# A change to a kernel

A Trainium2 kernel in raw Bass. Each change is traced through the code before it is run; then its result is given, and at the end why.

## The inputs

The reference program's inputs, by name, type and shape:

~~~text
x: float32 [1, 256, 512]
ctx_2048: float32 [1, 4096, 512]
L0_xattn_wq: float32 [512, 2048]
L0_xattn_wk: float32 [512, 512]
L0_xattn_wv: float32 [512, 512]
L0_xattn_wo: float32 [2048, 512]
L0_xattn_wk_ctx: float32 [512, 512]
L0_xattn_wv_ctx: float32 [512, 512]
L0_xattn_q_norm_w: float32 [128]
L0_xattn_k_norm_w: float32 [128]
L0_attn_W_in: float32 [2320, 512]
L0_attn_conv_w: float32 [1280, 4]
L0_attn_conv_b: float32 [1280]
L0_attn_dt_bias: float32 [16]
L0_attn_A_log: float32 [16]
L0_attn_D: float32 [16]
L0_attn_norm_weight: float32 [1024]
L0_attn_W_out: float32 [512, 1024]
L0_ffn_gate_w: float32 [512, 32]
L0_ffn_wg: float32 [32, 512, 192]
L0_ffn_wu: float32 [32, 512, 192]
L0_ffn_wd: float32 [32, 192, 512]
L0_ffn_sg: float32 [512, 384]
L0_ffn_su: float32 [512, 384]
L0_ffn_sd: float32 [384, 512]
~~~

## The kernel

This version passes the check below. Parts that the changes do not touch are left out, as marked.

~~~python
import numpy as np
import concourse.bass as bass
from concourse import mybir
F32 = mybir.dt.float32
F32R = mybir.dt.float32r
ALU = mybir.AluOpType
ACT = mybir.ActivationFunctionType
AX = mybir.AxisListType.X
P = 128
L, DM = 256, 512
TT = L // P
KD = DM // P
TC = 4096
NT = TC // P
NH, NKV, HD = 16, 4, 128
# ... lines 16 to 18 left out
KTILES = TK // P
NPAIR = KTILES // 2
# ... lines 21 to 40 left out
DI, NS, MH, MP = 1024, 128, 16, 64
DX = DI + 2 * NS
DCONV = 4
PAD = DCONV - 1
NCT = DX // P
PAIRS = (8, 0, 2, 4, 6)
NE, FE, TOPK, FS = 32, 192, 6, 384
NFS = FS // P
NFT = NFS + NE * FE // P
NRAW, NHL = 5, 5
DOWN_LAG = 2
# ... lines 52 to 72 left out
    def wait_ge(self, sem, value):
        if self.seen.get(sem.name, 0) < value:
            self.seen[sem.name] = value
            self.e.wait_ge(sem, value)
# ... lines 77 to 122 left out
    def add(self, h, qt, c, bank=None):
        bank = self.next_bank() if bank is None else bank
# ... lines 125 to 151 left out
def build_program(nc, t):
    from contextlib import ExitStack
    ctx = ExitStack()
    with ctx:
        def sem(name):
            return ctx.enter_context(nc.semaphore(name))
# ... lines 158 to 165 left out
        bank = [ctx.enter_context(nc.psum_tensor(f"bank{i}", [P, 512], F32)) for i in range(8)]
# ... lines 167 to 171 left out
        ident = keep.take("ident", [P])
        ones = keep.take("ones", [P])
        upto = keep.take("upto", [P])
# ... lines 175 to 182 left out
        nw = keep.take("nw", [DI // P])
# ... lines 184 to 242 left out
        x_pad = m23.take("x_pad", [NCT, PAD + L])
        xc = m23.take("xc", [NCT, L])
        gate = m23.take("gate", [TT, DI])
# ... lines 246 to 251 left out
        w_out = mv.take("w_out", [DI // P, DM])
# ... lines 253 to 255 left out
        state = mp.take("state", [DI])
        y = Region(nc, region["q"].base + 24576, 8192).take("y", [TT, DI])
        xD = Region(nc, region["v"].base + 24576, 8192).take("xD", [TT, DI])
        xds = Region(nc, region["k"].base + 5 * 6144, 4096).take("xds", [DI])
        ms = Region(nc, region["v"].base + 32768, 2048)
        conv_acc = [(ms if i < 2 else mv).take(f"conv_acc{i}", [L]) for i in range(4)]
        dtb = [keep.take(f"dt{i}", [TT, MH]) for i in range(9)]
        cs = keep.take("cs", [TT, MH])
        ncs = keep.take("ncs", [TT, MH])
        ecs = keep.take("ecs", [MH])
        dec0 = keep.take("dec0", [MH])
        g_m = [keep.take(f"g_m{i}", [P]) for i in range(2)]
        b_nat = keep.take("b_nat", [NS])
        junk = Region(nc, m23.base, 4096).take("junk", [DI])
        yT = Region(nc, m23.base + 4096, 8192).take("yT", [DI // P, L])
# ... lines 271 to 273 left out
        e_raw = [rr.take(f"e_raw{i}", [3, 512]) for i in range(NRAW)]
        hq, hs = region["q"].again(), Region(nc, region["v"].base, 24576)
        fs = Region(nc, region["spare"].base, region["spare"].size)
        e_hl = [reg.take(f"e_hl{i}", [2, 3, 512], F32R) for i, reg in enumerate([hq, hq, hs, hs, fs])]
        over_xc = Region(nc, m23.base + 14464, 10240)
        fn = over_xc.take("fn", [TT, DM])
# ... lines 280 to 294 left out
        cw = fs.take("cw", [TT, NE])
# ... lines 296 to 307 left out
        small_in, w_xb_in = sem("in_small"), sem("in_w_xb")
        w_xa_in, w_z_in, w_out_in = sem("in_w_xa"), sem("in_w_z"), sem("in_w_out")
        e_in, c_out = ctx_in + first_in, sem("out_c")
        comb_in, comb_total = (k_in + v_in)[:NE // 4], 16 * NKV
        ctx_total = [16 * (NBATCH // NCR)] * NCR + [16] * BT
        out_sent = sem("out_x")
        wc_hi, wc_lo, ctx_hi, ctx_lo, ctx_proj = sem("wc_hi"), sem("wc_lo"), sem("ctx_hi"), sem("ctx_lo"), sem("ctx_proj")
        ksq_done, kssq_done, krs_done, kn_done = sem("ksq"), sem("kssq"), sem("krs"), sem("kn")
        v_hi, v_lo, k_turned, ks_hi, ks_lo, k_tail = sem("v_hi"), sem("v_lo"), sem("k_turned"), sem("ks_hi"), sem("ks_lo"), sem("k_tail")
        w_hi, w_lo, xnT_hi, xnT_lo, rope_done = sem("w_hi"), sem("w_lo"), sem("xnT_hi"), sem("xnT_lo"), sem("rope_done")
        own_proj, own_sq, own_ssq, own_rs, own_nm, own_rot = (sem("own_" + n) for n in ("proj", "sq", "ssq", "rs", "nm", "rot"))
        own_turned, own_hi, own_lo, vself_hi, vself_lo = (sem("own_" + n) for n in ("turned", "hi", "lo", "vhi", "vlo"))
        scored, maxed, nmax, expd, pturned = sem("scored"), sem("maxed"), sem("nmax"), sem("expd"), sem("pturned")
        p_hi, p_lo, pv, inv, spread, rden_done = sem("p_hi"), sem("p_lo"), sem("pv"), sem("inv"), sem("spread"), sem("rden_done")
        ho_sum = sem("ho_sum")
# ... lines 323 to 329 stand in the diff
        xds_state = sem("xds_state")
        xds_off, st_yo, ydiag, yrow, xD1 = (sem(n) for n in ("xds_off", "st_yo", "ydiag", "yrow", "xD1"))
        y_turned, yT_done, ysq_done, ys2, yrs_done, yp, x2 = (sem(n) for n in ("y_turned", "yT_done", "ysq_done", "ys2", "yrs_done", "yp", "x2"))
        fT_h, fT_l, rl_ct, sg_done, sent, topk = (sem(n) for n in ("fT_h", "fT_l", "rl_ct", "sg_done", "sent", "topk"))
        gate_copied, gate_sum, up_copied, up_sum = sem("gate_copied"), sem("gate_sum"), sem("up_copied"), sem("up_sum")
        e_hi, e_lo, upped, silu, weighted, prod, act_hi, act_lo, downed, last_down, o_done = (
            sem(n) for n in ("e_hi", "e_lo", "upped", "silu", "weighted", "prod", "act_hi", "act_lo", "downed", "last_down", "o_done"))
# ... lines 337 to 353 left out
        def pair_weights(n, part):
            if part == 0:
                return wx_hi[n][:, :, :]
            xb, xa = (w_xb, w_xa) if part is None else (w_xb_lo, w_xa_lo)
            return xb[:, :, 0:L] if n == 0 else xa[:, :, PAIRS[n] * P:(PAIRS[n] + 2) * P]
# ... lines 359 to 364 stand in the diff
        v_, ex_, den2_, s_, s2_, ac_, rl_, dt_, dA_ = (d[:, :, :] for d in dtb)
        def token_halves(tt):
            return ((0, slice(0, KD)),) if tt == 0 else ((1, slice(0, 2)), (2, slice(2, KD)))
        def token_bank(tt, n):
            return bank[(6, 7, 6)[n]][:, :].rearrange("p (k t) -> p k t", k=KD)
        def pe_program(e):
            pe = Port(e)
            def three(dst, lhs, rhs, first=True, last=True):
                for m, (a, w) in enumerate(PRODUCTS):
                    done = e.matmul(dst, lhs(a), rhs(w), start=first and m == 0, stop=last and m == 2)
                return done
            def turn_rows(n, tt, src):
                b = 6 + tt
                for k in range(KD):
                    done = e.transpose(bank[b][:, k * P:(k + 1) * P], src[:, tt, k * P:(k + 1) * P], ident[:, :])
# ... lines 380 to 527 left out
            for n in range(NH * NPAIR - LAG, NH * NPAIR):
                in_turns([], weigh(n))
            for tt in range(TT):
                wait_bank_after(pe, tt, None)
                for h in range(NH):
                    if tt == 1 and h == NH // 2:
                        pe.wait_ge(ln_out, 3)
                        pe.wait_ge(ho, NH)
                        turn_rows(2, 0, un)
                    pe.wait_ge((wo_lo_d, wo_lo_p)[h % 2], h // 2 + 1)
                    pe.wait_ge(oT_lo, h + 1)
                    for m, (a, w) in enumerate([(0, wo_hi), (0, wo_lo), (1, wo_hi)]):
                        done = e.matmul(bank[tt][:, :], outT[a][:, h, tt * P:(tt + 1) * P], w[:, h, :],
# ... lines 541 to 553 stand in the diff
            project_z(0, 0)
            pe.wait_ge(ln_out, 4)
            turn_rows(3, 1, un)
            project_z(0, 1)
            pe.wait_ge(uT_done, 2)
            pe.wait_ge(w_xb_in, 16)
            pe.wait_ge(ho, NH - 1)
            for tt in range(TT):
                for k in range(KD):
                    done = e.matmul(bank[5][:, tt * MH:(tt + 1) * MH], uT[:, k, tt * P:(tt + 1) * P], w_xb[:, k, 2 * NS:], start=k == 0, stop=k == KD - 1)
            done.then_inc(dt_mm, 1)
            for n, lo in enumerate(PAIRS):
# ... lines 566 to 572 left out
                else:
                    pe.wait_ge(xpad_done, n - 2)
                    pe.wait_ge(tap, 2 * (n - 2))
                for i in range(2):
                    for k in range(KD):
# ... lines 578 to 594 stand in the diff
                pe.wait_ge(bank_sem, bank_count)
                for i in range(4):
                    done = e.transpose(bank[b][:, i * P:(i + 1) * P], xc[:, 4 * c + i, span], ident[:, :])
                done.then_inc(xt, 1)
            def decay_rows(tt, c, q, bank_sem, bank_count):
                b, h0 = BANK_DEC[tt, c][q], 8 * c + 4 * q
                pe.wait_ge(cs_done, 1)
                pe.wait_ge(bank_sem, bank_count)
                for i in range(4):
                    done = e.transpose(bank[b][:, i * P:(i + 1) * P], cs[:, tt, h0 + i:h0 + i + 1].to_broadcast([P, P]), ident[:, :])
                done.then_inc(drow, 1)
            def y_rows(tt, c, bank_sem, bank_count):
                b = BANK_Y[tt, c]
                pe.wait_ge(dmask, NUM[tt, c] + 1)
                pe.wait_ge(xr, 2 * NUM[tt, c] + 1)
                pe.wait_ge(bank_sem, bank_count)
                for i in range(8):
# ... lines 612 to 638 stand in the diff
                pe.wait_ge(bank_sem, bank_count)
# ... lines 640 to 645 stand in the diff
                pe.wait_ge(bnat_st, 3)
# ... lines 647 to 652 stand in the diff
                    pe.wait_ge(yT_done, 2)
                for b, lo, n in ((4, 0, 512),) if tt == 0 else ((5, 0, 256), (3, 256, 256)):
                    for k in range(4 * half, 4 * half + 4):
                        if turn_between and k == 4 * half + 2:
                            turn_between()
                        done = e.matmul(bank[b][:, 0:n], yT[:, k, tt * P:(tt + 1) * P], w_out[:, k, lo:lo + n], start=k == 0, stop=k == DI // P - 1)
                    if half:
                        done.then_inc(yp, 1)
            def route_logits(tt):
                pe.wait_ge(fT_l, 4 * tt + 2)
                pe.wait_ge(small_in, 112)
                pe.wait_ge(x2, 1)
                for k in range(KD):
# ... lines 666 to 672 stand in the diff
            y_rows(1, 1, dsub_d, 4)
            project_y(0, 1, turn_between=lambda: turn_y(1, 0, dsub_a, 4))
            turn_y(1, 1, xds_off, 1)
            pe.wait_ge(xds_off, 2)
            project_y(1, 0)
            pe.wait_ge(ln_out, 5)
            pe.wait_ge(yrow, 6)
# ... lines 680 to 699 stand in the diff
            for n, ks in token_halves(1):
# ... lines 701 to 713 stand in the diff
                        done = e.matmul(bank[b][:, 0:L], w[:, 1, m, k * P:(k + 1) * P], fT_parts[:, 0, k, :], start=False, stop=k == KD - 1)
                    done.then_inc(upped, 1)
            def down(j):
                w = e_hl[j % NHL]
                pe.wait_ge(act_lo, j + 1)
                if j == 0:
                    pe.wait_ge(x2, 3)
                    pe.wait_ge(topk, 19)
                for tt in range(TT):
                    done = three(bank[4 + tt][:, :], lambda a: act_hl[j % 3][a][:, tt * P:(tt + 1) * P], lambda d: w[:, d, 2, :], j == 0, j == NFT - 1)
                    if j == NFT - 1:
# ... lines 725 to 754 stand in the diff
                slot, s, tb = (i // BT) % 2, i % BT, 4 + i % 2
                dve.wait_ge(ks_hi, i + 1)
                hi_at, lo_at = (k_stage[slot][:, :, j, s * P:(s + 1) * P] for j in range(2))
                e.scalar_tensor_tensor(out=lo_at, in0=bank[tb][:, :].rearrange("p (g t) -> p g t", g=NKV), scalar=k_w[:, 0:1], in1=hi_at,
                                       op0=ALU.mult, op1=ALU.subtract).then_inc(ks_lo, 1)
            def after(i):
# ... lines 761 to 764 left out
                e.tensor_scalar(k_ssq[z][:, :], k_ssq[z][:, :], 1.0 / HD, 1e-6, ALU.mult, ALU.add).then_inc(kssq_done, 1)
                dve.wait_ge(v_hi, i + 1)
                e.tensor_tensor(v_stage[slot][:, :, 1, s, :], bank[2 + z][:, :].rearrange("p (g d) -> p g d", g=NKV), v_stage[slot][:, :, 0, s, :],
                                ALU.subtract).then_inc(v_lo, 1)
# ... lines 769 to 775 left out
            def own_split(n):
# ... lines 777 to 780 left out
                src = bank[7][:, :].rearrange("p (h t) -> p h t", h=4)
# ... lines 782 to 927 left out
            def softplus_steps():
# ... lines 929 to 935 left out
                yield e.tensor_tensor(s2_, s_, s_, ALU.mult).then_inc(dtc, 1)
                dve.wait_ge(dtc, 6)
                yield e.tensor_scalar(ac_, s2_, 1.0 / 17, None, ALU.mult).then_inc(dtc, 1)
                for n, q in enumerate(range(15, 2, -2)):
                    dve.wait_ge(dtc, 7 + n)
                    yield e.scalar_tensor_tensor(out=ac_, in0=ac_, scalar=1.0 / q, in1=s2_, op0=ALU.add, op1=ALU.mult).then_inc(dtc, 1)
                dve.wait_ge(dtc, 14)
                yield e.scalar_tensor_tensor(out=ac_, in0=ac_, scalar=1.0, in1=s_, op0=ALU.add, op1=ALU.mult).then_inc(dtc, 1)
                yield e.tensor_scalar(rl_, v_, 0.0, None, ALU.max).then_inc(dtc, 1)
                dve.wait_ge(dtc, 16)
                yield e.scalar_tensor_tensor(out=dt_, in0=ac_, scalar=2.0, in1=rl_, op0=ALU.mult, op1=ALU.add).then_inc(dtc, 1)
                dve.wait_ge(dtc, 17)
                dve.wait_ge(ea_done, 1)
                yield e.scalar_tensor_tensor(out=dA_, in0=dt_, scalar=-1.0, in1=ea2, op0=ALU.mult, op1=ALU.mult).then_inc(dtc, 1)
# ... lines 950 to 956 stand in the diff
                        if j == 0:
                            dve.wait_ge(tap, 2 * n + i + 1)
                        else:
                            dve.wait_ge(conv, 6 * n + 2 * (j - 1) + i + 1)
                        e.scalar_tensor_tensor(out=conv_acc[z][:, :], in0=x_pad[:, ct, j:j + L], scalar=conv_w[:, ct, j:j + 1], in1=conv_acc[z][:, :],
# ... lines 962 to 973 stand in the diff
            def x_rows(tt, c):
                b, hh, cc = BANK_X[tt, c], slice(8 * c, 8 * c + 8), slice(c * 512, (c + 1) * 512)
                src = bank[b][:, :].rearrange("p (h d) -> p h d", h=8)
                dve.wait_ge(xt, NUM[tt, c] + 1)
                dve.wait_ge(dtc, 17)
                e.tensor_tensor(xdt[tt][:, hh, :], src, dtb[7][:, tt, hh].unsqueeze(2).to_broadcast([P, 8, MP]), ALU.mult).then_inc(xr, 1)
                dve.wait_ge(xp, 5)
                e.tensor_tensor(xD[:, tt, cc].rearrange("p (h d) -> p h d", h=8), src, d_all[:, hh].unsqueeze(2).to_broadcast([P, 8, MP]),
                                ALU.mult).then_inc(xr, 1)
            def decay_rows(tt, c):
                b, h0 = BANK_DEC[tt, c][0], 8 * c
                dve.wait_ge(drow, 2 * NUM[tt, c] + 1)
                dve.wait_ge(cs_done, 1)
                e.tensor_tensor(decays[tt][:, h0:h0 + 4, :], bank[b][:, :].rearrange("p (h l) -> p h l", h=4),
                                cs[:, tt, h0:h0 + 4].unsqueeze(2).to_broadcast([P, 4, P]), ALU.min).then_inc(dsub_d, 1)
            def mask_rows(tt, c):
                hh = slice(8 * c, 8 * c + 8)
                dve.wait_ge(dec_e, 2 * NUM[tt, c] + 2)
                dve.wait_ge(gq, tt + 1)
                e.tensor_tensor(decays[tt][:, hh, :], decays[tt][:, hh, :], g_m[tt][:, :].unsqueeze(1).to_broadcast([P, 8, P]), ALU.mult).then_inc(dmask, 1)
            def y_rows(tt, c):
                b, cc, n = BANK_Y[tt, c], slice(c * 512, (c + 1) * 512), NUM[tt, c]
                dve.wait_ge(ydiag, n + 1)
                if tt:
                    dve.wait_ge(xD1, c + 1)
                else:
# ... lines 1000 to 1012 stand in the diff
            def second_sum(tt):
                if tt == 0:
                    dve.wait_ge(yp, 1)
                    dve.wait_ge(yrs_done, 1)
                    e.scalar_tensor_tensor(out=x_sb[:, 0, :], in0=bank[4][:, :], scalar=yrs[:, 0, :], in1=x_sb[:, 0, :],
                                           op0=ALU.mult, op1=ALU.add).then_inc(x2, 1)
# ... lines 1019 to 1021 left out
                for i in range(2):
                    cols = slice(256 * i, 256 * i + 256)
                    dve.wait_ge(yp, 2 + i)
                    e.scalar_tensor_tensor(out=x_sb[:, 1, cols], in0=bank[(5, 3)[i]][:, 0:256], scalar=yrs[:, 1, :], in1=x_sb[:, 1, cols],
                                           op0=ALU.mult, op1=ALU.add).then_inc(x2, 1)
                    dve.wait_ge(x2, 2 + i)
# ... lines 1028 to 1044 stand in the diff
                dve.wait_ge(st_yo, c + 3)
                dve.wait_ge(xds_state, 2)
# ... lines 1047 to 1065 stand in the diff
                    dve.wait_ge(fT_h, n + 1)
                    e.tensor_tensor(fT_hl[1][:, k, sl], token_bank(tt, n)[:, k], fT_hl[0][:, k, sl], ALU.subtract).then_inc(fT_l, 1)
                for n, k in token_halves(tt):
                    e.tensor_copy(fT[:, k, sl], token_bank(tt, n)[:, k]).then_inc(fT_l, 1)
            dve.wait_ge(x2, 1)
            layernorm(4, 0, fn)
            rest_of_e(0)
# ... lines 1073 to 1081 stand in the diff
                e.max(top[:, tt, :], scores_x[:, tt, :]).then_inc(topk, 1)
            for tt in range(TT):
                dve.wait_ge(topk, 1 + tt)
                e.tensor_copy(top[:, tt, TOPK:8], scores_x[:, tt, NE:NE + 2]).then_inc(topk, 1)
            for tt in range(TT):
                dve.wait_ge(topk, 3 + tt)
                e.match_replace(replaced[:, tt, :], top[:, tt, :], scores_x[:, tt, :], -4.0).then_inc(topk, 1)
            for tt in range(TT):
                dve.wait_ge(topk, 5 + tt)
                e.tensor_scalar(replaced[:, tt, 0:NE], replaced[:, tt, 0:NE], -3.0, None, ALU.is_lt).then_inc(topk, 1)
            for tt in range(TT):
                dve.wait_ge(topk, 7 + tt)
                e.tensor_tensor(cw[:, tt, :], replaced[:, tt, 0:NE], scores_x[:, tt, 0:NE], ALU.mult).then_inc(topk, 1)
# ... lines 1095 to 1118 left out
            def gate_up(j):
# ... lines 1120 to 1127 left out
                e.tensor_tensor(hid[z][1][:, :], hid[z][0][:, :], up_w[z][:, :], ALU.mult).then_inc(prod, 1)
            def rest_of_act(j):
                dve.wait_ge(act_hi, j + 1)
                e.tensor_tensor(act_hl[j % 3][1][:, :], hid[j % 2][1][:, :], act_hl[j % 3][0][:, :], ALU.subtract).then_inc(act_lo, 1)
            for j in range(NFT):
                sum_gate(j)
                if j:
                    rest_of_act(j - 1)
                sum_up(j)
                gate_up(j)
# ... lines 1138 to 1144 stand in the diff
                dve.wait_ge(last_down, tt + 1)
                e.tensor_tensor(fn[:, tt, :], x_sb[:, tt, :], bank[4 + tt][:, :], ALU.add).then_inc(o_done, 1)
        def act_program(e):
            act = Port(e)
            def split_ctx(i):
# ... lines 1150 to 1156 left out
                e.copy(ctx_hl[z][:, 0], ctx_raw[b % NCR][:, s]).then_inc(ctx_hi, 1)
# ... lines 1158 to 1279 left out
            act.wait_ge(small_in, 112)
            e.activation(ea[:, :], a_log[:, :], ACT.Exp).then_inc(ea_done, 1)
            act.wait_ge(pturned, NH * NPAIR)
            act.wait_ge(pv, NH * NPAIR)
            for n in range(len(PAIRS)):
                act.wait_ge(w_xa_in if n else w_xb_in, 16)
                e.copy(pair_weights(n, 0), pair_weights(n, None)).then_inc(wx_hi_done, 1)
            for tt in range(TT):
                sl = slice(tt * P, (tt + 1) * P)
                act.wait_ge(ln_turned, 3 + tt)
                e.copy(uT[:, :, sl], bank[6 + tt][:, :].rearrange("p (k t) -> p k t", k=KD)).then_inc(uT_done, 1)
                act.wait_ge(wo_done, TT)
                act.wait_ge(uT_done, tt + 1)
# ... lines 1293 to 1303 stand in the diff
                    ct = PAIRS[n] + i
                    if n >= 2:
                        act.wait_ge(xc_done, 2 * (n - 2) + i + 1)
                    e.activation(conv_acc[2 * (n % 2) + i][:, :], bank[n % 3][:, i * L:(i + 1) * L], ACT.Copy,
                                 scale=conv_w[:, ct, PAD:PAD + 1]).then_inc(tap, 1)
                e.copy(x_pad[:, PAIRS[n]:PAIRS[n] + 2, PAD:], bank[n % 3][:, :].rearrange("p (c t) -> p c t", c=2)).then_inc(xpad_done, 1)
            pad_x(0)
            for n, lo in enumerate(PAIRS):
                if n + 1 < len(PAIRS):
                    pad_x(n + 1)
# ... lines 1314 to 1323 stand in the diff
            def decay_rows(tt, c):
                d = NUM[tt, c]
                act.wait_ge(dsub_d, d + 1)
                for i in range(4):
                    row = decays[tt][:, 8 * c + i, :]
                    done = e.activation(row, row, ACT.Exp, bias=ncs[:, tt, 8 * c + i:8 * c + i + 1], scale=1.0)
                done.then_inc(dec_e, 1)
                h0, b = 8 * c + 4, BANK_DEC[tt, c][1]
                act.wait_ge(drow, 2 * d + 2)
                for i in range(4):
                    done = e.activation(decays[tt][:, h0 + i, :], bank[b][:, i * P:(i + 1) * P], ACT.Relu, bias=cs[:, tt, h0 + i:h0 + i + 1], scale=-1.0)
                done.then_inc(dsub_a, 1)
                rows = decays[tt][:, h0:h0 + 4, :]
                act.wait_ge(dsub_a, d + 1)
                e.activation(rows, rows, ACT.Exp, scale=-1.0).then_inc(dec_e, 1)
            def scale_of_y(tt):
                act.wait_ge(yrow, 4 * tt + 4)
                act.wait_ge(zp, 4)
# ... lines 1342 to 1354 stand in the diff
                if j >= NHL:
                    act.wait_ge(downed, j - NHL + 1)
                e.copy(e_hl[j % NHL][:, 0], e_raw[j % NRAW][:, :, :]).then_inc(e_hi, 1)
            def tokens_turned(tt):
                sl = slice(tt * P, (tt + 1) * P)
                act.wait_ge(ln_turned, 5 + tt)
                act.wait_ge(yrow, 8)
# ... lines 1362 to 1373 stand in the diff
            def copy_gate(j):
                act.wait_ge(upped, 2 * j + 1)
                if j >= 2:
                    act.wait_ge(gate_sum, j - 1)
                e.copy(gate_2[j % 2][:, :], bank[GATE_UP[j % 3][0]][:, L:2 * L]).then_inc(gate_copied, 1)
            def copy_up(j):
# ... lines 1380 to 1382 left out
                e.copy(up_2[j % 2][:, :], bank[GATE_UP[j % 3][1]][:, L:2 * L]).then_inc(up_copied, 1)
            def silu_of(j):
                act.wait_ge(gate_sum, j + 1)
                e.activation(hid[j % 2][0][:, :], hid[j % 2][0][:, :], ACT.Silu).then_inc(silu, 1)
            def main_of_act(j):
# ... lines 1388 to 1390 left out
                e.copy(act_hl[j % 3][0][:, :], hid[j % 2][1][:, :]).then_inc(act_hi, 1)
            for j in range(NFT):
                copy_gate(j)
                if j:
# ... lines 1395 to 1401 stand in the diff
            pool = Port(e)
            e.memset(ident[:, :], 0.0).then_inc(consts, 1)
            e.memset(ones[:, :], 1.0).then_inc(consts, 1)
# ... lines 1405 to 1407 left out
            e.affine_select(out=ident[:, :], in_=ident[:, :], compare_op=ALU.not_equal, fill=1.0, base=0, pattern=[[-1, P]],
                            channel_multiplier=1).then_inc(consts, 1)
            e.affine_select(out=upto[:, :], in_=ones[:, :], compare_op=ALU.is_ge, fill=0.0, base=0, pattern=[[1, P]],
# ... lines 1411 to 1446 left out
            def finish_head(h):
                pool.wait_ge(oT_hi, h + 1)
                e.tensor_tensor(outT[1][:, h, :], head_out[h % 2][:, :], outT[0][:, h, :], ALU.subtract).then_inc(oT_lo, 1)
            def rest_of_wo(i):
                if i % 2:
                    pool.wait_ge(wo_hi_done, i + 1)
                    e.tensor_tensor(wo_lo[:, i, :], wo_sb[:, i, :], wo_hi[:, i, :], ALU.subtract).then_inc(wo_lo_p, 1)
            for h in range(NH):
                for kk in range(NPAIR):
# ... lines 1456 to 1458 left out
                        finish_head(h - 1)
            finish_head(H15)
            for i in range(NPAIR - WO_FROM, NH):
# ... lines 1462 to 1472 stand in the diff
                pool.wait_ge(dec_exp, 1)
                e.tensor_tensor(xds[:, c * 512:(c + 1) * 512].rearrange("p (h d) -> p h d", h=8), xdt[0][:, hh, :],
                                dec0[:, hh].unsqueeze(2).to_broadcast([P, 8, MP]), ALU.mult).then_inc(xds_state, 1)
# ... lines 1476 to 1481 stand in the diff
                e.tensor_tensor(yrs[:, tt, :], ysum[:, tt, :], power[:, 0:1], ALU.pow).then_inc(yrs_done, 1)
            inverse_std(4, 0)
            inverse_std(5, 1)
            pool.wait_ge(yp, 3)
            for i in range(2):
                e.memset(scores_x[:, :, NE + i:NE + i + 1], -1.0 - i).then_inc(sent, 1)
            for j in range(NFS, NFT):
# ... lines 1489 to 1493 left out
                if ex0 == ex1:
                    done = e.tensor_tensor(half[:, :], half[:, :], comb[:, ex0, :], ALU.mult)
# ... lines 1496 to 1670 left out
    a["w_out"] = tiles(i["L0_attn_W_out"].T)
# ... lines 1672 to 1701 left out
~~~

## The check

Each version is built for the chip and then run in the instruction-level simulator with its race detector on. The run must end, and the outputs must be finite and agree with the reference within bounds. A version can fail by a data race, a semaphore race, a deadlock, NaN or inf, wrong values, a read of memory that it has not written, or a refusal by the build. The simulator fills memory that was never written with NaN and refuses most reads of bytes that still belong to an earlier tile. The race detector takes semaphore waits and drains, with what follows from them, as order. Queue order serves between TensorE's matmuls and transposes, except in the row-tile case below; on another engine it does not order a compute instruction's write after an earlier compute instruction's read, whatever the distance. It also counts as data races, when nothing orders them, two engines on one PSUM bank and 32-partition quadrant, reads included; two matmuls from different row tiles of one tiling mode into one bank and quadrant; and two Pool instructions in which different Q7 cores both read or both write the same 16 partitions, the cores being counted from each operand's start partition. A wait on an engine's compute instruction covers its earlier compute instructions. Most reads of SBUF or PSUM bytes last written under another tensor's name are refused, padding included.

## Change 1, to the kernel above

~~~diff
--- before.py
+++ after.py
@@ -323,7 +323,7 @@
         ho, oT_hi, oT_lo = sem("ho"), sem("oT_hi"), sem("oT_lo")
         wo_hi_done, wo_lo_d, wo_lo_p, wo_done, x1 = sem("wo_hi_done"), sem("wo_lo_dve"), sem("wo_lo_pool"), sem("wo_done"), sem("x1")
         wx_hi_done, wx_lo_done, uT_hi, uT_lo, tap = (sem(n) for n in ("wx_hi", "wx_lo", "uT_hi", "uT_lo", "tap"))
-        uT_done, ea_done, pads_w_out, zp, gated_z = (sem(n) for n in ("uT_done", "ea_done", "pads_w_out", "zp", "gated_z"))
+        uT_done, ea_done, pads, zp, gated_z = (sem(n) for n in ("uT_done", "ea_done", "pads", "zp", "gated_z"))
         dt_mm, dtc, dt_exp, xp, xpad_done, conv, xc_done = (sem(n) for n in ("dt_mm", "dtc", "dt_exp", "xp", "xpad_done", "conv", "xc_done"))
         cs_done, gm_bt, gq, bnat_st, xt, xr = (sem(n) for n in ("cs_done", "gm_bt", "gq", "bnat_st", "xt", "xr"))
         dec_exp, drow, dsub_d, dsub_a, dec_e, dmask = (sem(n) for n in ("dec_exp", "drow", "dsub_dve", "dsub_act", "dec_e", "dmask"))
@@ -359,6 +359,7 @@
         H15 = NH - 1
         BANK_X = {(0, 0): 2, (0, 1): 5, (1, 0): 7, (1, 1): 4}
         BANK_DEC = {(0, 0): (1, 3), (0, 1): (4, 6), (1, 0): (5, 1), (1, 1): (7, 0)}
+        BANK_Z = {(0, 0): 3, (0, 1): 4, (1, 0): 0, (1, 1): 4}
         BANK_Y = {(0, 0): 3, (0, 1): 6, (1, 0): 6, (1, 1): 7}
         GATE_UP = ((0, 1), (2, 3), (6, 7))
         NUM = {(0, 0): 0, (0, 1): 1, (1, 0): 2, (1, 1): 3}
@@ -541,13 +542,10 @@
                                         start=h == 0 and m == 0, stop=h == NH - 1 and m == 2)
                 done.then_inc(wo_done, 1)
             def project_z(tt, c):
-                b = (3, 4)[c]
+                b = BANK_Z[tt, c]
                 pe.wait_ge(uT_done, tt + 1)
                 pe.wait_ge(w_z_in, 16)
-                if tt:
-                    pe.wait_ge(gated_z, c + 1)
-                else:
-                    pe.wait_ge(p_lo, NH * NPAIR)
+                pe.wait_ge(*((p_lo, NH * NPAIR) if tt == 0 else (bnat_st, 1) if c == 0 else (dsub_d, 2)))
                 for k in range(KD):
                     done = e.matmul(bank[b][:, :], uT[:, k, tt * P:(tt + 1) * P], w_z[:, k, c * 512:(c + 1) * 512], start=k == 0, stop=k == KD - 1)
                 done.then_inc(zp, 1)
@@ -578,17 +576,6 @@
                         done = three(bank[b][:, i * L:(i + 1) * L], lambda a: pair_weights(n, a)[:, k, i * P:(i + 1) * P],
                                      lambda w: uT_hl[w][:, k, :], k == 0, k == KD - 1)
                 done.then_inc(xp, 1)
-            project_z(1, 0)
-            pe.wait_ge(dtc, 18)
-            e.matmul(bank[5][:, 0:TT * MH], upto[:, :], dA_.rearrange("p t h -> p (t h)"), start=True, stop=True)
-            e.matmul(bank[5][:, 64:64 + MH], ones[:, :], dtb[8][:, 0, :], start=True, stop=True).then_inc(dt_mm, 1)
-            for tt in range(TT):
-                b, span = 6 + tt, slice(tt * P, (tt + 1) * P)
-                pe.wait_ge(uT_done, tt + 1)
-                pe.wait_ge(xc_done, 2)
-                e.matmul(bank[b][:, 0:P], xc[:, 8, span], xc[:, 9, span], start=True, stop=True).then_inc(gm_bt, 1)
-            pe.wait_ge(xpad_done, 4)
-            e.transpose(bank[0][:, 0:P], xc[:, 8, 0:P], ident[:, :]).then_inc(gm_bt, 1)
             def x_rows(tt, c, bank_sem, bank_count):
                 b, span = BANK_X[tt, c], slice(tt * P, (tt + 1) * P)
                 pe.wait_ge(xc_done, 6 + 4 * c)
@@ -612,27 +599,6 @@
                     h = 8 * c + i
                     done = e.matmul(bank[b][:, i * MP:(i + 1) * MP], decays[tt][:, h, :], xdt[tt][:, h, :], start=True, stop=True)
                 done.then_inc(ydiag, 1)
-            x_rows(0, 0, xpad_done, 3)
-            decay_rows(0, 0, 0, xpad_done, 5)
-            project_z(1, 1)
-            x_rows(0, 1, cs_done, 3)
-            decay_rows(0, 0, 1, gated_z, 3)
-            decay_rows(0, 1, 0, gated_z, 4)
-            decay_rows(0, 1, 1, gq, 1)
-            x_rows(1, 0, gq, 2)
-            for c in range(2):
-                b = (0, 2)[c]
-                pe.wait_ge(bnat_st, 1)
-                pe.wait_ge(xds_state, c + 1)
-                pe.wait_ge(xr, 2)
-                e.matmul(bank[b][:, :], b_nat[:, :], xds[:, c * 512:(c + 1) * 512], start=True, stop=True).then_inc(st_yo, 1)
-            decay_rows(1, 0, 0, xr, 4)
-            decay_rows(1, 0, 1, dsub_d, 1)
-            y_rows(0, 0, dsub_a, 1)
-            x_rows(1, 1, dsub_d, 2)
-            y_rows(0, 1, dsub_a, 2)
-            decay_rows(1, 1, 0, xr, 6)
-            decay_rows(1, 1, 1, bnat_st, 2)
             def turn_y(tt, c, bank_sem, bank_count):
                 b = ((1, 3), (0, 2))[tt][c]
                 pe.wait_ge(yrow, 2 * NUM[tt, c] + 2)
@@ -640,6 +606,38 @@
                 for i in range(4):
                     done = e.transpose(bank[b][:, i * P:(i + 1) * P], y[:, tt, (4 * c + i) * P:(4 * c + i + 1) * P], ident[:, :])
                 done.then_inc(y_turned, 1)
+            x_rows(0, 0, xpad_done, 3)
+            pe.wait_ge(dtc, 18)
+            e.matmul(bank[5][:, 0:TT * MH], upto[:, :], dA_.rearrange("p t h -> p (t h)"), start=True, stop=True)
+            e.matmul(bank[5][:, 64:64 + MH], ones[:, :], dtb[8][:, 0, :], start=True, stop=True).then_inc(dt_mm, 1)
+            for tt in range(TT):
+                b, span = 6 + tt, slice(tt * P, (tt + 1) * P)
+                pe.wait_ge(uT_done, tt + 1)
+                pe.wait_ge(xc_done, 2)
+                e.matmul(bank[b][:, 0:P], xc[:, 8, span], xc[:, 9, span], start=True, stop=True).then_inc(gm_bt, 1)
+            pe.wait_ge(xpad_done, 4)
+            e.transpose(bank[0][:, 0:P], xc[:, 8, 0:P], ident[:, :]).then_inc(gm_bt, 1)
+            decay_rows(0, 0, 0, xpad_done, 5)
+            x_rows(0, 1, cs_done, 3)
+            x_rows(1, 0, gq, 2)
+            decay_rows(0, 0, 1, gated_z, 1)
+            decay_rows(0, 1, 0, gated_z, 2)
+            decay_rows(0, 1, 1, gq, 1)
+            project_z(1, 0)
+            for c in range(2):
+                b = (1, 2)[c]
+                pe.wait_ge(bnat_st, 1)
+                pe.wait_ge(xds_state, c + 1)
+                pe.wait_ge(dsub_d, 1)
+                pe.wait_ge(xr, 2)
+                e.matmul(bank[b][:, :], b_nat[:, :], xds[:, c * 512:(c + 1) * 512], start=True, stop=True).then_inc(st_yo, 1)
+            decay_rows(1, 0, 0, xr, 4)
+            y_rows(0, 0, dsub_a, 1)
+            decay_rows(1, 0, 1, bnat_st, 2)
+            decay_rows(1, 1, 0, xr, 6)
+            decay_rows(1, 1, 1, gated_z, 3)
+            project_z(1, 1)
+            y_rows(0, 1, dsub_a, 2)
             turn_y(0, 0, dsub_a, 3)
             for c in range(2):
                 b = (2, 5)[c]
@@ -647,6 +645,7 @@
                 if c:
                     pe.wait_ge(dsub_d, 3)
                 e.matmul(bank[b][:, :], xc[:, 9, P:2 * P], state[:, c * 512:(c + 1) * 512], start=True, stop=True).then_inc(st_yo, 1)
+            x_rows(1, 1, gated_z, 4)
             def project_y(tt, half, turn_between=None):
                 pe.wait_ge(yT_done, 2 * tt + half + 1)
                 if tt:
@@ -666,7 +665,7 @@
                     done = e.matmul(bank[4][:, tt * NE:(tt + 1) * NE], fT[:, k, tt * P:(tt + 1) * P], gate_w[:, k, :], start=k == 0, stop=k == KD - 1)
                 done.then_inc(rl_ct, 1)
             turn_y(0, 1, yrow, 1)
-            pe.wait_ge(pads_w_out, 9)
+            pe.wait_ge(w_out_in, 16)
             pe.wait_ge(xr, 8)
             project_y(0, 0)
             y_rows(1, 0, yrow, 4)
@@ -680,20 +679,22 @@
             turn_rows(4, 0, fn)
             project_y(1, 1)
             route_logits(0)
-            def up_half(tt):
-                w, span = e_hl[0], slice(tt * P, (tt + 1) * P)
-                pe.wait_ge(e_lo, 1)
+            def up_half(j, tt, kinds=(0, 1)):
+                w, span = e_hl[j], slice(tt * P, (tt + 1) * P)
+                pe.wait_ge(e_lo, j + 1)
                 pe.wait_ge(yT_done, 4)
                 for k0 in (0, 2):
                     pe.wait_ge(fT_l, 3 + k0 // 2 if tt else 1)
-                    for m, b in enumerate(GATE_UP[0]):
+                    for m in kinds:
+                        b = GATE_UP[j][m]
                         for k in (k0, k0 + 1):
                             e.matmul(bank[b][:, :].rearrange("p (x t) -> p x t", x=2)[:, :, span], w[:, 0, m, k * P:(k + 1) * P],
                                      fT_parts[:, :, k, span], start=k == 0, stop=False)
                             done = e.matmul(bank[b][:, span], w[:, 1, m, k * P:(k + 1) * P], fT_parts[:, 0, k, span], start=False, stop=k == KD - 1)
                         if tt and k0:
                             done.then_inc(upped, 1)
-            up_half(0)
+            up_half(0, 0)
+            up_half(1, 0, (0,))
             pe.wait_ge(ln_out, 6)
             pe.wait_ge(yrow, 8)
             pe.wait_ge(fT_l, 2)
@@ -701,13 +702,17 @@
                 for k in range(KD)[ks]:
                     done = e.transpose(token_bank(1, n)[:, k], fn[:, 1, k * P:(k + 1) * P], ident[:, :])
             done.then_inc(ln_turned, 1)
-            up_half(1)
+            pe.wait_ge(x2, 3)
+            up_half(1, 0, (1,))
+            up_half(0, 1)
             def up(j):
                 w = e_hl[j % NHL]
                 pe.wait_ge(e_lo, j + 1)
                 if j >= 3:
                     pe.wait_ge(prod, j - 2)
                 for m, b in enumerate(GATE_UP[j % 3]):
+                    if j == 2 and m == 1:
+                        turn_weights_of_experts()
                     for k in range(KD):
                         e.matmul(bank[b][:, :].rearrange("p (x t) -> p x t", x=2), w[:, 0, m, k * P:(k + 1) * P], fT_parts[:, :, k, :],
                                  start=k == 0, stop=False)
@@ -725,30 +730,30 @@
                         done.then_inc(last_down, 1)
                 if j < NFT - 1:
                     done.then_inc(downed, 1)
-            for j in range(NFT):
-                if j:
-                    up(j)
-                else:
-                    route_logits(1)
-                if j == 1:
-                    pe.wait_ge(topk, 18)
-                    pe.wait_ge(x2, 3)
-                    for tt in range(TT):
-                        done = e.transpose(bank[5][0:NE, tt * P:(tt + 1) * P], cw[:, tt, :], ident[:, :])
-                    done.then_inc(rl_ct, 1)
-                if j >= DOWN_LAG:
-                    down(j - DOWN_LAG)
+            def turn_weights_of_experts():
+                pe.wait_ge(topk, 18)
+                pe.wait_ge(x2, 3)
+                for tt in range(TT):
+                    done = e.transpose(bank[5][0:NE, tt * P:(tt + 1) * P], cw[:, tt, :], ident[:, :])
+                done.then_inc(rl_ct, 1)
+            route_logits(1)
+            up_half(1, 1)
+            for j in range(DOWN_LAG, NFT):
+                up(j)
+                down(j - DOWN_LAG)
             for j in range(NFT - DOWN_LAG, NFT):
                 down(j)
         def dve_program(e):
             dve = Port(e)
-            def layernorm(n, tt, write_to):
+            def layernorm(n, tt, write_to, between=None):
                 if n < 5:
                     e.bn_stats(stats[:, tt, :], x_sb[:, tt, :]).then_inc(ln_stat, 1)
                 dve.wait_ge(ln_stat, 3 * n + 1)
                 e.bn_aggr(moments[:, tt, :], stats[:, tt, :] if n < 5 else stats[:, :, :]).then_inc(ln_stat, 1)
                 dve.wait_ge(ln_stat, 3 * n + 2)
                 e.tensor_scalar(shifted[:, tt, :], moments[:, tt, 1:2], 1e-5, None, ALU.add).then_inc(ln_stat, 1)
+                if between:
+                    between()
                 dve.wait_ge(ln_rstd, n + 1)
                 e.tensor_scalar(write_to[:, tt, :], x_sb[:, tt, :], moments[:, tt, 0:1], rstd[:, tt, :], ALU.subtract, ALU.mult).then_inc(ln_out, 1)
             def rest_of_k(i):
@@ -950,7 +955,7 @@
             softplus = softplus_steps()
             for n, lo in enumerate(PAIRS):
                 dve.wait_ge(xpad_done, n + 1)
-                dve.wait_ge(pads_w_out, 1)
+                dve.wait_ge(pads, 1)
                 for j in range(DCONV - 1):
                     for i in range(2):
                         ct, z = lo + i, 2 * (n % 2) + i
@@ -962,12 +967,11 @@
                                                op0=ALU.mult, op1=ALU.add).then_inc(conv, 1)
                     for _ in range((1, 2, 3, 0, 0)[n]):
                         next(softplus, None)
-                    if n == len(PAIRS) - 1 and j == 1:
-                        dve.wait_ge(dt_mm, 2)
-                        e.tensor_copy(cs[:, :, :].rearrange("p t h -> p (t h)"), bank[5][:, 0:TT * MH]).then_inc(cs_done, 1)
-                        e.tensor_scalar(ncs[:, :, :].rearrange("p t h -> p (t h)"), bank[5][:, 0:TT * MH], -1.0, None, ALU.mult).then_inc(cs_done, 1)
-                        dve.wait_ge(cs_done, 1)
-                        e.tensor_tensor(dec0[:, :], bank[5][:, 64:64 + MH], cs[:, 0, :], ALU.subtract).then_inc(cs_done, 1)
+            dve.wait_ge(dt_mm, 2)
+            e.tensor_copy(cs[:, :, :].rearrange("p t h -> p (t h)"), bank[5][:, 0:TT * MH]).then_inc(cs_done, 1)
+            e.tensor_scalar(ncs[:, :, :].rearrange("p t h -> p (t h)"), bank[5][:, 0:TT * MH], -1.0, None, ALU.mult).then_inc(cs_done, 1)
+            dve.wait_ge(cs_done, 1)
+            e.tensor_tensor(dec0[:, :], bank[5][:, 64:64 + MH], cs[:, 0, :], ALU.subtract).then_inc(cs_done, 1)
             for tt in range(TT):
                 dve.wait_ge(gm_bt, tt + 1)
                 e.tensor_tensor(g_m[tt][:, :], bank[6 + tt][:, 0:P], upto[:, :], ALU.mult).then_inc(gq, 1)
@@ -1000,13 +1004,14 @@
                     dve.wait_ge(xr, 2 * n + 2)
                 e.tensor_tensor(y[:, tt, cc], bank[b][:, :], xD[:, tt, cc], ALU.add).then_inc(yrow, 1)
                 dve.wait_ge(yrow, 2 * n + 1)
-                dve.wait_ge(gated_z, 2 * tt + 2)
+                dve.wait_ge(gated_z, (2, 5)[tt])
                 e.tensor_tensor(y[:, tt, cc], y[:, tt, cc], gate[:, tt, cc], ALU.mult).then_inc(yrow, 1)
             def turn_y(tt, c):
                 b = ((1, 3), (0, 2))[tt][c]
                 dve.wait_ge(y_turned, 2 * tt + c + 1)
                 dve.wait_ge(xc_done, 10)
-                e.tensor_copy(yT[:, 4 * c:4 * c + 4, tt * P:(tt + 1) * P], bank[b][:, :].rearrange("p (k t) -> p k t", k=4)).then_inc(yT_done, 1)
+                e.tensor_tensor(yT[:, 4 * c:4 * c + 4, tt * P:(tt + 1) * P], bank[b][:, :].rearrange("p (k t) -> p k t", k=4),
+                                nw[:, 4 * c:4 * c + 4].unsqueeze(2).to_broadcast([P, 4, P]), ALU.mult).then_inc(yT_done, 1)
             def scale_of_y(tt):
                 dve.wait_ge(ysq_done, tt + 1)
                 e.tensor_scalar(ysum[:, tt, :], ysum[:, tt, :], 1.0 / DI, 1e-5, ALU.mult, ALU.add).then_inc(ys2, 1)
@@ -1028,17 +1033,17 @@
                     done = e.bn_stats(stats[:, i, :], x_sb[:, 1, cols])
                 done.then_inc(ln_stat, 1)
             x_rows(0, 0)
+            decay_rows(0, 0)
             x_rows(0, 1)
-            decay_rows(0, 0)
             decay_rows(0, 1)
+            x_rows(1, 0)
             mask_rows(0, 0)
-            x_rows(1, 0)
             decay_rows(1, 0)
+            y_rows(0, 0)
             mask_rows(0, 1)
-            y_rows(0, 0)
-            x_rows(1, 1)
+            decay_rows(1, 1)
+            mask_rows(1, 0)
             y_rows(0, 1)
-            decay_rows(1, 1)
             turn_y(0, 0)
             for c in range(2):
                 b, cc, hh = (2, 5)[c], slice(c * 512, (c + 1) * 512), slice(8 * c, 8 * c + 8)
@@ -1047,19 +1052,26 @@
                 dve.wait_ge(dec_exp, 2)
                 e.tensor_tensor(xds[:, cc].rearrange("p (h d) -> p h d", h=8), bank[b][:, :].rearrange("p (h d) -> p h d", h=8),
                                 ecs[:, hh].unsqueeze(2).to_broadcast([P, 8, MP]), ALU.mult).then_inc(xds_off, 1)
+            x_rows(1, 1)
             turn_y(0, 1)
-            mask_rows(1, 0)
             mask_rows(1, 1)
             scale_of_y(0)
             y_rows(1, 0)
             y_rows(1, 1)
             turn_y(1, 0)
             scale_of_y(1)
+            turn_y(1, 1)
             second_sum(0)
             def rest_of_e(j):
                 src, dst = e_raw[j % NRAW], e_hl[j % NHL]
                 dve.wait_ge(e_hi, j + 1)
                 e.tensor_tensor(dst[:, 1], src[:, :, :], dst[:, 0], ALU.subtract).then_inc(e_lo, 1)
+            def rest_of_third(m0, m1):
+                src, dst = e_raw[2 % NRAW], e_hl[2 % NHL]
+                dve.wait_ge(e_hi, 3)
+                done = e.tensor_tensor(dst[:, 1, m0:m1], src[:, m0:m1, :], dst[:, 0, m0:m1], ALU.subtract)
+                if m1 == 3:
+                    done.then_inc(e_lo, 1)
             def tokens_turned(tt):
                 sl = slice(tt * P, (tt + 1) * P)
                 for n, k in token_halves(tt):
@@ -1073,9 +1085,10 @@
             rest_of_e(1)
             tokens_turned(0)
             second_sum(1)
-            layernorm(5, 1, fn)
+            layernorm(5, 1, fn, between=lambda: rest_of_third(0, 1))
+            rest_of_third(1, 3)
             tokens_turned(1)
-            rest_of_e(2)
+            rest_of_e(3)
             dve.wait_ge(sg_done, 1)
             dve.wait_ge(sent, 2)
             for tt in range(TT):
@@ -1138,7 +1151,7 @@
                 if j == 0:
                     dve.wait_ge(rl_ct, 3)
                     e.tensor_copy(cT[:, :], bank[5][0:NE, 0:L]).then_inc(topk, 1)
-                if 1 <= j and j + 2 < NFT:
+                if 2 <= j and j + 2 < NFT:
                     rest_of_e(j + 2)
             rest_of_act(NFT - 1)
             for tt in range(TT):
@@ -1293,11 +1306,11 @@
                 e.copy(uT_hl[0][:, :, sl], uT[:, :, sl]).then_inc(uT_hi, 1)
             act.wait_ge(dtc, 2)
             e.activation(ex_, ac_, ACT.Exp, scale=-1.0).then_inc(dt_exp, 1)
-            def gate_z(tt, c):
+            def take_z(tt, c):
                 act.wait_ge(zp, 2 * tt + c + 1)
-                e.activation(gate[:, tt, c * 512:(c + 1) * 512], bank[(3, 4)[c]][:, :], ACT.Silu).then_inc(gated_z, 1)
-            gate_z(0, 0)
-            gate_z(0, 1)
+                e.activation(gate[:, tt, c * 512:(c + 1) * 512], bank[BANK_Z[tt, c]][:, :], ACT.Copy if tt else ACT.Silu).then_inc(gated_z, 1)
+            take_z(0, 0)
+            take_z(0, 1)
             def pad_x(n):
                 act.wait_ge(xp, n + 1)
                 for i in range(2):
@@ -1314,10 +1327,8 @@
                 for i in range(2):
                     act.wait_ge(conv, 6 * n + 5 + i)
                     e.activation(xc[:, lo + i, :], conv_acc[2 * (n % 2) + i][:, :], ACT.Silu, bias=conv_b[:, lo + i:lo + i + 1]).then_inc(xc_done, 1)
-            gate_z(1, 0)
             act.wait_ge(gm_bt, 3)
             e.copy(b_nat[:, :], bank[0][:, 0:P]).then_inc(bnat_st, 1)
-            gate_z(1, 1)
             act.wait_ge(cs_done, 3)
             e.activation(dec0[:, :], dec0[:, :], ACT.Exp).then_inc(dec_exp, 1)
             e.activation(ecs[:, :], cs[:, 1, :], ACT.Exp).then_inc(dec_exp, 1)
@@ -1342,13 +1353,17 @@
                 act.wait_ge(xp, 5)
                 e.activation(junk[:, :], y[:, tt, :], ACT.Square, accum_out=ysum[:, tt, :]).then_inc(ysq_done, 1)
             decay_rows(0, 0)
+            take_z(1, 0)
             decay_rows(0, 1)
             for c in range(2):
                 act.wait_ge(st_yo, c + 1)
-                e.copy(state[:, c * 512:(c + 1) * 512], bank[(0, 2)[c]][:, :]).then_inc(bnat_st, 1)
+                e.copy(state[:, c * 512:(c + 1) * 512], bank[(1, 2)[c]][:, :]).then_inc(bnat_st, 1)
             decay_rows(1, 0)
+            take_z(1, 1)
             decay_rows(1, 1)
             scale_of_y(0)
+            act.wait_ge(gated_z, 4)
+            e.activation(gate[:, 1, :], gate[:, 1, :], ACT.Silu).then_inc(gated_z, 1)
             scale_of_y(1)
             def main_of_e(j):
                 act.wait_ge(e_in[j % NRAW], ctx_total[j % NRAW] + 16 * (j // NRAW + 1))
@@ -1362,12 +1377,10 @@
                 for n, k in token_halves(tt):
                     e.copy(fT_hl[0][:, k, sl], token_bank(tt, n)[:, k]).then_inc(fT_h, 1)
             main_of_e(0)
-            act.wait_ge(y_turned, 4)
-            act.wait_ge(yT_done, 3)
-            e.copy(yT[:, 4:8, P:2 * P], bank[2][:, :].rearrange("p (k t) -> p k t", k=4)).then_inc(yT_done, 1)
             main_of_e(1)
             tokens_turned(0)
             main_of_e(2)
+            main_of_e(3)
             tokens_turned(1)
             act.wait_ge(rl_ct, 2)
             e.activation(scores_x[:, :, 0:NE], bank[4][:, 0:TT * NE].rearrange("p (t e) -> p t e", t=TT), ACT.Sigmoid).then_inc(sg_done, 1)
@@ -1395,7 +1408,7 @@
                     main_of_act(j - 1)
                 silu_of(j)
                 copy_up(j)
-                if j + 3 < NFT:
+                if j and j + 3 < NFT:
                     main_of_e(j + 3)
             main_of_act(NFT - 1)
         def pool_program(e):
@@ -1462,11 +1475,7 @@
                 rest_of_wo(i)
             for tt in range(TT):
                 inverse_std(2 + tt, tt)
-            e.memset(x_pad[:, :, 0:PAD], 0.0).then_inc(pads_w_out, 1)
-            pool.wait_ge(w_out_in, 16)
-            pool.wait_ge(small_in, 112)
-            for k in range(DI // P):
-                e.tensor_tensor(w_out[:, k, :], w_out[:, k, :], nw[:, k:k + 1].to_broadcast([P, DM]), ALU.mult).then_inc(pads_w_out, 1)
+            e.memset(x_pad[:, :, 0:PAD], 0.0).then_inc(pads, 1)
             for c in range(2):
                 hh = slice(8 * c, 8 * c + 8)
                 pool.wait_ge(xr, 2 * c + 1)
@@ -1476,6 +1485,7 @@
             for c in range(2):
                 cc = slice(c * 512, (c + 1) * 512)
                 pool.wait_ge(xds_off, c + 1)
+                pool.wait_ge(xr, 6 + 2 * c)
                 e.tensor_tensor(xD[:, 1, cc], xD[:, 1, cc], xds[:, cc], ALU.add).then_inc(xD1, 1)
             for tt in range(TT):
                 pool.wait_ge(ys2, tt + 1)
~~~

### Trace

1. Hunks in order.
- `pads_w_out` becomes `pads`. `BANK_Z` is new: z uses banks 3, 4, 0, 4.
- `project_z` waits become p_lo, bnat_st 1 or dsub_d 2.
- The PE middle section is reordered; `st_yo` moves to banks 1, 2; `x_rows(1,1)` moves later.
- PE waits `w_out_in` itself.
- `up_half` takes j and kinds; experts' transpose moves inside `up(2)`.
- DVE: cs block after the conv loop; `turn_y` multiplies by `nw`; new order; `rest_of_third`; `rest_of_e(3)` early.
- ACT: `take_z` copies tt=1 raw, one later Silu makes gated_z 5; `main_of_e(3)` early; the yT copy is removed.
- Pool: the w_out scaling is removed; `xr` wait added.

2. PE banks, first part. Pairs use banks 0,1,2,0,1.
- `x_rows(0,0)` in bank 2 waits xpad_done 3, the ACT copy that ends pair 2's reads.
- The cs matmuls in bank 5 wait dtc 18.
- The bank 0 transpose waits xpad_done 4 (pair 3); decay in bank 1 waits xpad_done 5 (pair 4).
- `x_rows(0,1)` in bank 5 waits cs_done 3, the last of three DVE reads.
- `x_rows(1,0)` in bank 7 waits gq 2.
- Decays in banks 3, 4, 6 wait gated_z 1, gated_z 2 and gq 1, each the reader of that bank.

3. PE banks, middle.
- `project_z(1,0)` in bank 0 waits bnat_st 1, the `b_nat` copy.
- `st_yo` in bank 1 waits dsub_d 1 and in bank 2 xr 2.
- decay(1,0,0) in bank 5: xr 4. `y_rows(0,0)` in bank 3: dsub_a 1, after the Relu reads.
- decay(1,0,1) in bank 1: bnat_st 2, the state copy from `(1, 2)[0]`.
- decay(1,1,0) in bank 7: xr 6. decay(1,1,1) in bank 0: gated_z 3.
- `project_z(1,1)` in bank 4: dsub_d 2, DVE's read for (0,1).
- `y_rows(0,1)` in bank 6: dsub_a 2. `turn_y(0,0)` in bank 1: dsub_a 3.
- The second st_yo pair in banks 2 and 5: bnat_st 3 and dsub_d 3.
- `x_rows(1,1)` in bank 4: gated_z 4. `project_y(0,0)` then reuses bank 4 after xr 8.

The Trainium skill's PSUM page makes any two engines on one bank and quadrant a collision, reads included; each handover above has a semaphore from the last reader.

4. Do counts still match the new orders? drow runs (0,0) 1,2; (0,1) 3,4; (1,0) 5,6; (1,1) 7,8, as `2 * NUM + 1` expects. xt runs 1 to 4 in NUM order. DVE's xr gives 2, 4, 6, 8; dsub_d 1 to 4; dmask 1 to 4. Each has a single incrementing engine. yT_done is now entirely DVE, 1 to 4 in queue order, which leaves no mixed increments.

5. Is there a cycle in the middle?
- DVE waits dt_mm 2 after all convs; PE needs only xc_done 6, dtc 18 and xpad_done 4, all available from the conv loop.
- DVE decay(1,0) needs drow 5, behind st_yo, which needs xds_state 2 (Pool, xr 3) and bnat_st 1.
- DVE decay(1,1) needs drow 7, behind bnat_st 2 from ACT after its decay(0,1), which needs dsub_d 2.
- ACT `take_z(1,1)` needs zp 4, which needs gated_z 3 and dsub_d 2, both earlier.
- ACT's Silu gives gated_z 5 after `scale_of_y(0)` (yrow 4); DVE then needs 5 in `y_rows(1,0)`. DVE has issued everything for yrow 4 by then.
- DVE `turn_y(1,1)` precedes `second_sum(0)`; PE reaches that transpose after `project_y(0,1)`, needing yrow 8 and xds_off 1 only.

No engine waits on its own later work.

6. Removing the Pool scaling drops Pool's waits on w_out_in 16 and small_in 112. Who orders `nw` for DVE now? ACT waits `small_in, 112` before `ea_done`, and DVE's softplus waits `ea_done, 1`. The pulls are 3 + 6 + 9 = 18, so that generator step runs inside the conv loop. PE takes `pe.wait_ge(w_out_in, 16)` for w_out. The algebra holds: yT[p, k, t] times nw[p, k] equals scaling row p of w_out[:, k]. ysum comes from y and is untouched. The operand pair is one PSUM tensor and one SBUF broadcast, legal on VectorE.

7. xD[1]: Pool adds after `xds_off` and now xr 6 or 8. `x_rows(1,1)` follows the xds_off loop on DVE, so without the new line c=1 would run early; with it, the read follows the write. Pool's c=1 wait needs `x_rows(1,1)`, which needs nothing of Pool's later work.

8. yT spans m23 bytes 4096 to 12288. x_pad is 10 x 259 x 4 = 10360 bytes from byte 4096 on, so yT lies inside x_pad and covers nothing of xc. x_pad is read by the convs, and DVE's `turn_y` waits xc_done 10 before it writes yT. fn starts at 14464, which is xc offset 0, and covers rows 0 to 3, read by `x_rows(·,0)`. The late `x_rows(1,1)` reads rows 4 to 7, not these; DVE waits xt 4 before its own `x_rows(1,1)`, ahead of the fn write.

9. Gate in place: `act.wait_ge(gated_z, 4)` orders Silu after both copies; DVE reads after 5, and tt=0 waits 2, satisfied by the two early Silus.

10. Tail on PE. `up_half(1, 0, (0,))` writes bank 2 after yT_done 4, DVE's read of it. Bank 3 waits `x2, 3`, the last read in `second_sum(1)`. up_half(0,1) gives upped 1, 2 and up_half(1,1) gives 3, 4, as copy_gate and copy_up expect. Does start in the second half clear the first half's bits? It does, over the whole bank, but tt=0 columns are complete by then. `up(2)` uses banks 6 and 7 after fT_l 6 from `route_logits(1)`. The expert transpose in bank 5 needs topk 18 and x2 3; DVE's topk needs nothing later from PE than rl_ct 2, so DVE's later rl_ct 3 wait is met mid-`up(2)`.

11. e counts. e_lo: 1, 2, third (inc only at `m1 == 3`), 4, then `rest_of_e(4)` at j=2 with e_hi 5 from ACT j=1. `main_of_e(5)` at ACT j=2 waits downed 1, given by down(0) after `up(2)`. The `between` lambda waits e_hi 3, from ACT after `tokens_turned(0)`, with no link back to layernorm 5.

12. `main_of_e(3)` now writes e_hl[3] (v base bytes 12288 to 24576) before ACT waits on upped 1 or ln_turned 6. Could PE's `project_y(1,1)` still read w_out there? The base of `mv` is left out, so this cannot be decided. Likewise for where w_z and uT lie against y, which is now written before `project_z(1,1)`. Neither is guessed at.

13. No printed line yields a fault. The riskiest visible access is the `st_yo` write to bank 1 and its reuse, held by `pe.wait_ge(dsub_d, 1)` and bnat_st 2. The residual risk is an unseen overlay under e_hl[3] or y, which would appear as a data race. The forecast is a pass.

Verdict before the run: it passes the check (chance of passing: 69 in 100).

### Result

The version passed the check. It also gave the right result on a Trainium2 chip.

## Why change 1 passed

A near version failed with a data race:

~~~text
RaceCondition: Single-core race (core 0)
READ(xD_173) without proper synchronization with prior op WRITE(xD_173) which is DVE instruction #1098, but this READ is only synchronized with DVE instructions through #1096.
Prior Instruction I-9301 : DVE TensorTensor out=[dt.float32@xD_173_set+1536:[[2048, 128], [1, 512]]] in=[dt.float32@bank4_set:[[512, 128], [1, 512]], dt.float32@d_all_64_set+8:[[16, 128], [1, 8], [0, 64]]] op=AluOpType.mult  update:S[xr]++1
[cut]
~~~

From that version to this one:

~~~diff
--- before.py
+++ after.py
@@ -1486,4 +1486,5 @@
                 cc = slice(c * 512, (c + 1) * 512)
                 pool.wait_ge(xds_off, c + 1)
+                pool.wait_ge(xr, 6 + 2 * c)
                 e.tensor_tensor(xD[:, 1, cc], xD[:, 1, cc], xds[:, cc], ALU.add).then_inc(xD1, 1)
             for tt in range(TT):
~~~

It holds because each moved block, and each reader of what it writes, kept or gained a wait on the access it must follow. The easiest place to break was `x_rows(1, 1)` on DVE, moved from ahead of the `xds_off` loop to after it.

Before, Pool's `pool.wait_ge(xds_off, c + 1)` also covered the `xD` write: by the check, a wait on an engine's compute instruction covers its earlier compute instructions. After the move the second `xds_off` increment comes before that write, so the wait says nothing about it.

The line `pool.wait_ge(xr, 6 + 2 * c)` restores the order. DVE raises `xr` twice per `x_rows`, in the order (0,0), (0,1), (1,0), (1,1), so `xD[:, 1, cc]` is ready at 6 for c=0 and at 8 for c=1.

The near version lacks only that line. Its message names the write at `xD_173_set+1536`, which is 1024 + 512, so tt=1, c=1, fed from `bank4`, as `BANK_X` gives for (1, 1). The write is DVE #1098; the read is ordered only through #1096, likely the second `xds_off` multiply. The reader is not named; it is likely Pool's add. The c=0 wait of 6 is redundant, since `x_rows(1, 0)` still precedes the loop.

The trace in hindsight. Step 7 decided it: it named the moved `x_rows(1,1)`, the new wait and its values 6 and 8, and checked that Pool's wait closes no cycle. The near version's race is the fault it foresaw.

Step 5 is false in "PE needs only xc_done 6, dtc 18 and xpad_done 4": the increment to dt_mm 2 stands before `pe.wait_ge(xpad_done, 4)`, and the printed wait ahead of it is xpad_done 3, in `x_rows(0, 0, xpad_done, 3)`. The conclusion stands.

Step 13 ranks the `st_yo` bank reuse as riskiest, but its waits do hold. Step 12 rested on left-out lines; the pass settles its two overlay doubts for the simulator.

To carry over. When a block moves later on one engine, list each consumer on another engine that was ordered only by a wait on a later instruction of that engine, and check that the instruction it waits on is still the moved write or a compute instruction behind it; if not, a wait on the moved write's own semaphore with a recounted value restores the order.
